# Target attention over a behavioural history: value and output projections applied as two matmuls once per round in place of a folded per-head weight, with the PE, ACT and DVE slot schedule and the drain length adjusted

A Trainium2 kernel in raw Bass, reviewed for correctness before it was run.

## The reference

~~~python
import numpy as np
import jax
import jax.numpy as jnp
def _softmax(x, axis=-1):
    return jax.nn.softmax(x, axis=axis)
def _gelu(x):
    return jax.nn.gelu(x, approximate=True)
def _silu(x):
    return jax.nn.silu(x)
def _sigmoid(x):
    return jax.nn.sigmoid(x)
def _layernorm(x, axis=-1, eps=1e-05):
    m = jnp.mean(x, axis=axis, keepdims=True)
    v = jnp.var(x, axis=axis, keepdims=True)
    return (x - m) / jnp.sqrt(v + eps)
def _scatter_add(tgt, idx, src, axis=0):
    return tgt.at[idx].add(src)
def _segment_sum(src, seg, n):
    return jax.ops.segment_sum(src, seg, n)
kernel_name = 'mk_rec_standalone_d1_rec_r8_dde62c'
def setup_inputs(seed: int=0):
    np.random.seed(seed)
    _w = jnp.asarray
    def _rec_inputs():
        import jax
        import jax.numpy as jnp
        _rk = jax.random.key(seed)
        r_target_item = -9.80646e-05 + 1.00041 * jax.random.normal(jax.random.fold_in(_rk, 1), (2048, 128), jnp.float32)
        r_history_sequence = -9.97791e-05 + 0.999858 * jax.random.normal(jax.random.fold_in(_rk, 2), (2048, 200, 128), jnp.float32)
        r_mask = jax.random.randint(jax.random.fold_in(_rk, 3), (2048, 200), 0, 2, jnp.int32)
        return (r_target_item, r_history_sequence, r_mask)
    r_target_item, r_history_sequence, r_mask = _rec_inputs()
    def _L0_rec_setup():
        import jax, jax.numpy as jnp
        import numpy as np
        B, S, D = (512, 200, 128)
        A, H = (128, 4)
        HD = A // H
        SCALE = HD ** 0.5
        NEG = -1000000000.0
        key = jax.random.key(seed)
        ks = jax.random.split(key, 7)
        return {'target_item': jax.random.normal(ks[0], (B, D), dtype=jnp.float32), 'history_sequence': jax.random.normal(ks[1], (B, S, D), dtype=jnp.float32), 'mask': jax.random.randint(ks[2], (B, S), 0, 2, dtype=jnp.int32), 'W_q': jax.random.normal(ks[3], (D, A), dtype=jnp.float32) / np.sqrt(D), 'W_k': jax.random.normal(ks[4], (D, A), dtype=jnp.float32) / np.sqrt(D), 'W_v': jax.random.normal(ks[5], (D, A), dtype=jnp.float32) / np.sqrt(D), 'W_o': jax.random.normal(ks[6], (A, D), dtype=jnp.float32) / np.sqrt(A)}
    _L0_rec_all = _L0_rec_setup()
    _L0_rec_in = {k: v for k, v in _L0_rec_all.items() if k in ('W_q', 'W_k', 'W_v', 'W_o')}
    del _L0_rec_all
    return {'r_target_item': r_target_item, 'r_history_sequence': r_history_sequence, 'r_mask': r_mask, 'L0_rec_W_q': _L0_rec_in['W_q'], 'L0_rec_W_k': _L0_rec_in['W_k'], 'L0_rec_W_v': _L0_rec_in['W_v'], 'L0_rec_W_o': _L0_rec_in['W_o']}
def reference(r_target_item, r_history_sequence, r_mask, L0_rec_W_q, L0_rec_W_k, L0_rec_W_v, L0_rec_W_o):
    import jax
    import jax.numpy as jnp
    def _L0_rec_ref(target_item, history_sequence, mask, W_q, W_k, W_v, W_o):
        import jax, jax.numpy as jnp
        import numpy as np
        B, S, D = (512, 200, 128)
        A, H = (128, 4)
        HD = A // H
        SCALE = HD ** 0.5
        NEG = -1000000000.0
        b = target_item.shape[0]
        q = (target_item @ W_q).reshape(b, H, HD)
        k = (history_sequence @ W_k).reshape(b, S, H, HD)
        v = (history_sequence @ W_v).reshape(b, S, H, HD)
        scores = jnp.einsum('bhd,bshd->bhs', q, k) / SCALE
        scores = jnp.where(mask[:, None, :] == 0, NEG, scores)
        attn = jax.nn.softmax(scores, axis=-1)
        out = jnp.einsum('bhs,bshd->bhd', attn, v).reshape(b, A)
        return out @ W_o
    y = _L0_rec_ref(r_target_item, r_history_sequence, r_mask, L0_rec_W_q, L0_rec_W_k, L0_rec_W_v, L0_rec_W_o)
    return y
_drawn_inputs = setup_inputs
def setup_inputs(seed=0):
    import zlib
    import numpy as np
    out = dict(_drawn_inputs(seed))
    spreads = {}
    factors = {}
    for name, (base, spread) in spreads.items():
        noise = np.random.default_rng([zlib.crc32(name.encode()), seed]).standard_normal(out[name].shape)
        drawn = base * np.exp(spread * noise) if base else spread * noise
        out[name] = jnp.asarray(drawn.astype(out[name].dtype))
    for name, factor in factors.items():
        out[name] = (out[name] * factor).astype(out[name].dtype)
    return out
~~~

## The kernel before

This version passed the check below.

~~~python
from contextlib import ExitStack
import concourse.bass as bass
from concourse import mybir
ALU = mybir.AluOpType
ACT = mybir.ActivationFunctionType
F32 = mybir.dt.float32
I32 = mybir.dt.int32
def target_attention(nc, target, history, mask, w_q, w_k, w_v, w_o, out):
    B, S, D = history.shape
    P = 128
    H = 4
    HD = D // H
    HALF = S // 2
    SPLIT = 96
    TILES = 4
    PAIR = 2
    QUAD = 4
    STEP = TILES * PAIR
    STEPS = 4
    GROUPS = 4
    GROUP = STEP * STEPS
    SLOTS = STEPS * GROUPS
    ROUND = GROUP * GROUPS
    ROUNDS = B // ROUND
    BANKS = STEP // 2
    LAG_S = 1
    LAG_C = 6
    TAIL = 7
    NEG = 1e9
    INV_SCALE = float(HD) ** -0.5
    assert D == P and H * GROUP == P and HALF <= P and B % ROUND == 0
    history_v = history.rearrange("b (p t) d -> p b (t d)", t=2)
    with ExitStack() as ctx:
        def sb(name, shape, dt=F32):
            return ctx.enter_context(nc.sbuf_tensor(name, shape, dt))
        def ps(name, shape):
            return ctx.enter_context(nc.psum_tensor(name, shape, F32))
        def sem(name):
            return ctx.enter_context(nc.semaphore(name))
        hist = sb("hist", [P, SLOTS, STEP, 2, D])
        hist_t = [sb(f"hist_t{i}", [P, STEP, S]) for i in range(2)]
        u_pad = [sb(f"u_pad{i}", [P, STEPS, TILES, 32]) for i in range(2)]
        p_pad = [sb(f"p_pad{i}", [P, 2, STEPS // 2, TILES, 32]) for i in range(2)]
        x_sb = sb("x_sb", [P, D])
        x_t = sb("x_t", [P, ROUND])
        u_sb = sb("u_sb", [P, ROUND, H])
        pair_sel = sb("pair_sel", [P, PAIR])
        quad_sel = sb("quad_sel", [P, QUAD])
        sel_sum = sb("sel_sum", [P, PAIR])
        mask_sb = [sb(f"mask{g}", [P, S], I32) for g in range(GROUPS)]
        keep = [sb(f"keep{i}", [P, S]) for i in range(2)]
        fill = [sb(f"fill{i}", [P, S]) for i in range(2)]
        half_score = sb("half_score", [P, S])
        full_score = sb("full_score", [P, S])
        kept = sb("kept", [P, S])
        neg_score = sb("neg_score", [P, S])
        neg_max = sb("neg_max", [P, 1])
        probs = sb("probs", [P, S])
        row_sum = sb("row_sum", [P, 1])
        inv_sum = sb("inv_sum", [P, 1])
        quad_inv = sb("quad_inv", [P, QUAD])
        ctx_part = [sb(f"ctx_part{i}", [P, D]) for i in range(QUAD - 1)]
        ctx_sb = sb("ctx_sb", [P, D])
        ctx_t = sb("ctx_t", [P, H, ROUND])
        out_sb = sb("out_sb", [ROUND, D])
        w_in = sb("w_in", [P, 4, P])
        w_t = sb("w_t", [P, 3, P])
        w_head = sb("w_head", [P, H, 2, P])
        ident = sb("ident", [P, P])
        ps_t = [ps(f"ps_t{q}", [P, 512]) for q in range(BANKS)]
        ps_s = ps("ps_s", [P, 512])
        ps_c = ps("ps_c", [P, 512])
        ps_p = ps("ps_p", [P, 512])
        ps_y = ps("ps_y", [P, 512])
        w_loaded = sem("w_loaded")
        x_loaded = sem("x_loaded")
        hist_loaded = [sem(f"hist_loaded{s}") for s in range(SLOTS)]
        mask_loaded = [sem(f"mask_loaded{g}") for g in range(GROUPS)]
        out_stored = sem("out_stored")
        zeroed = sem("zeroed")
        ident_ready = sem("ident_ready")
        u_pad_zero = sem("u_pad_zero")
        p_pad_zero = sem("p_pad_zero")
        w_t_done = sem("w_t_done")
        w_t_copied = sem("w_t_copied")
        w_head_done = sem("w_head_done")
        w_head_act = sem("w_head_act")
        w_head_dve = sem("w_head_dve")
        x_t_done = sem("x_t_done")
        x_t_copied = sem("x_t_copied")
        u_done = sem("u_done")
        u_copied = sem("u_copied")
        banks_done = sem("banks_done")
        even_copied = sem("even_copied")
        odd_copied = sem("odd_copied")
        u_pad_ready = sem("u_pad_ready")
        fill_ready = sem("fill_ready")
        mask_ready = sem("mask_ready")
        scores_done = sem("scores_done")
        sel_ready = sem("sel_ready")
        half_ready = sem("half_ready")
        scores_read = sem("scores_read")
        kept_ready = sem("kept_ready")
        masked = sem("masked")
        max_ready = sem("max_ready")
        exp_done = sem("exp_done")
        inv_ready = sem("inv_ready")
        probs_t_done = sem("probs_t_done")
        p_pad_ready = sem("p_pad_ready")
        ctx_done = sem("ctx_done")
        quad_inv_ready = sem("quad_inv_ready")
        ctx_part_ready = sem("ctx_part_ready")
        ctx_copied = sem("ctx_copied")
        ctx_t_done = sem("ctx_t_done")
        ctx_t_copied = sem("ctx_t_copied")
        out_done = sem("out_done")
        out_copied = sem("out_copied")
        block = ctx.enter_context(nc.Block())
        def wait(eng, semaphore, rnd, per_round, offset):
            count = rnd * per_round + offset
            if isinstance(rnd, int):
                if count > 0:
                    eng.wait_ge(semaphore, count)
            else:
                assert per_round + offset > 0
                eng.wait_ge(semaphore, count)
        def rounds(eng, one_round):
            one_round(0, range(SLOTS), True, False)
            with eng.Fori(1, ROUNDS) as rnd:
                one_round(rnd, range(SLOTS), False, False)
            one_round(ROUNDS, range(TAIL), False, True)
        def pad_columns(pad, shares, width):
            return bass.AP(pad.tensor, pad.offset,
                           [list(pad.ap[0]), [32 * TILES + width, shares], [32, TILES], [1, width]])
        @block.sync
        def _(sp):
            for n, w in enumerate((w_q, w_k, w_v, w_o)):
                sp.dma_start(w_in[:, n, :], w).then_inc(w_loaded, 16)
            def one_round(rnd, slots, first, tail):
                if tail:
                    return
                wait(sp, x_t_done, rnd, 1, 0)
                sp.dma_start(x_sb[:, :], target[bass.ds(rnd * ROUND, ROUND), :]).then_inc(x_loaded, 16)
                for s in slots:
                    gr, k = divmod(s, STEPS)
                    wait(sp, ctx_done, rnd, SLOTS // 2, s // 2 + 1 - SLOTS // 2)
                    for a, b in ((0, SPLIT), (SPLIT, HALF)):
                        sp.dma_start(
                            hist[a:b, s].rearrange("p b t d -> p b (t d)"),
                            history_v[a:b, bass.ds(rnd * ROUND + s * STEP, STEP), :],
                        ).then_inc(hist_loaded[s], 16)
                    if k == 0:
                        wait(sp, mask_ready, rnd, GROUPS, gr + 1 - GROUPS)
                        rows = mask[bass.ds(rnd * ROUND + gr * GROUP, GROUP), :]
                        sp.dma_start(mask_sb[gr][:, :],
                                     rows.unsqueeze(1).broadcast_to([GROUP, H, S])).then_inc(mask_loaded[gr], 16)
            rounds(sp, one_round)
            sp.wait_ge(out_stored, 16 * ROUNDS)
        @block.gpsimd
        def _(pool):
            pool.memset(ident[:, :], 0.0).then_inc(zeroed, 1)
            pool.wait_ge(zeroed, 1)
            pool.affine_select(out=ident[:, :], in_=ident[:, :], compare_op=ALU.not_equal, fill=1.0,
                               base=0, pattern=[[-1, P]], channel_multiplier=1).then_inc(ident_ready, 1)
            for pad in u_pad:
                pool.memset(pad[:, :, :, :], 0.0).then_inc(u_pad_zero, 1)
            def one_round(rnd, slots, first, tail):
                for s in slots:
                    if (s == 2 * STEPS + 1 or (tail and s == TAIL - 1)) and not first:
                        wait(pool, out_copied, rnd, 1, 0)
                        pool.dma_start(out[bass.ds((rnd - 1) * ROUND, ROUND), :],
                                       out_sb[:, :]).then_inc(out_stored, 16)
            rounds(pool, one_round)
        @block.tensor
        def _(pe):
            pe.wait_ge(ident_ready, 1)
            pe.wait_ge(w_loaded, 64)
            for n in range(3):
                mm = pe.transpose(ps_p[:, n * P:(n + 1) * P], w_in[:, n, :], ident[:, :])
            mm.then_inc(w_t_done, 1)
            pe.wait_ge(w_t_copied, 1)
            for h in range(H):
                rows = slice(h * HD, (h + 1) * HD)
                pe.matmul(ps_t[h][:, 0:P], w_t[rows, 0, :], w_t[rows, 1, :], start=True, stop=True)
                pe.matmul(ps_t[h][:, P:2 * P], w_t[rows, 2, :], w_in[rows, 3, :],
                          start=True, stop=True).then_inc(w_head_done, 1)
            def one_round(rnd, slots, first, tail):
                for s in slots:
                    gr, k = divmod(s, STEPS)
                    if s == 0 and not tail:
                        wait(pe, x_loaded, rnd, 16, 16)
                        wait(pe, ctx_t_copied, rnd, PAIR * GROUPS, -2 * PAIR)
                        pe.transpose(ps_y[:, 0:ROUND], x_sb[:, :], ident[:, :]).then_inc(x_t_done, 1)
                    if not tail:
                        wait(pe, hist_loaded[s], rnd, 32, 32)
                        for q in range(BANKS):
                            if first and s == 0:
                                pe.wait_ge(w_head_act if q % 2 == 0 else w_head_dve, 2)
                            wait(pe, even_copied if q % 2 == 0 else odd_copied, rnd, 2 * SLOTS,
                                 2 * (s - 1) + q // 2 + 1)
                            for j in (2 * q, 2 * q + 1):
                                for t in range(2):
                                    at = (j % 2) * S + t * HALF
                                    mm = pe.transpose(ps_t[q][:, at:at + HALF], hist[0:HALF, s, j, t, :],
                                                      ident[0:HALF, 0:HALF])
                            mm.then_inc(banks_done, 1)
                    if s == 0 and not tail:
                        wait(pe, x_t_copied, rnd, 1, 1)
                        wait(pe, p_pad_ready, rnd, 2 * GROUPS, -2)
                        for h in range(H):
                            mm = pe.matmul(ps_p[:, h * ROUND:(h + 1) * ROUND], w_head[:, h, 0, :],
                                           x_t[:, :], start=True, stop=True)
                        mm.then_inc(u_done, 1)
                    if not (first and s < LAG_S) and not (tail and s >= LAG_S):
                        m = (s - LAG_S) % SLOTS
                        mg, mk = divmod(m, STEPS)
                        wait(pe, even_copied, rnd, 2 * SLOTS, 2 * (s - LAG_S + 1))
                        wait(pe, odd_copied, rnd, 2 * SLOTS, 2 * (s - LAG_S + 1))
                        if mk == 0:
                            wait(pe, u_pad_ready, rnd, GROUPS, mg + 1)
                            wait(pe, scores_read, rnd, GROUPS, mg)
                        for g in range(TILES):
                            mm = pe.matmul(ps_s[32 * g:32 * g + 32, 0:PAIR * S], u_pad[mg % 2][:, mk, g, :],
                                           hist_t[m % 2][:, PAIR * g:PAIR * (g + 1), :],
                                           start=(mk == 0), stop=(mk == STEPS - 1))
                        mm.then_inc(scores_done, 1)
                    if k == 1 and not (first and gr == 0) and not (tail and gr > 0):
                        wait(pe, exp_done, rnd, GROUPS, gr)
                        if gr == 0 and not tail:
                            wait(pe, u_copied, rnd, 1, 1)
                        else:
                            wait(pe, p_pad_ready, rnd, 2 * GROUPS, 2 * (gr - 1))
                        for t in range(2):
                            mm = pe.transpose(ps_p[0:HALF, t * P:(t + 1) * P],
                                              probs[:, t * HALF:(t + 1) * HALF], ident[:, :])
                        mm.then_inc(probs_t_done, 1)
                    if k == 1 and not (first and gr < 2):
                        wait(pe, ctx_copied, rnd, GROUPS, gr - 1)
                        if gr == 0 and not tail:
                            wait(pe, x_t_copied, rnd, 1, 1)
                        elif gr == 2:
                            wait(pe, out_copied, rnd, 1, 0)
                        else:
                            wait(pe, ctx_t_copied, rnd, PAIR * GROUPS, PAIR * (gr - 2))
                        pe.transpose(ps_y[:, P:2 * P], ctx_sb[:, :], ident[:, :]).then_inc(ctx_t_done, 1)
                    if s == STEPS + 2 and not first:
                        wait(pe, ctx_t_copied, rnd, PAIR * GROUPS, 0)
                        for h in range(H):
                            mm = pe.matmul(ps_y[:, 2 * P:3 * P], ctx_t[:, h, :], w_head[:, h, 1, :],
                                           start=(h == 0), stop=(h == H - 1))
                        mm.then_inc(out_done, 1)
                    if s % 2 == 0 and not (first and s < LAG_C) and not (tail and s >= LAG_C):
                        m = (s - LAG_C) % SLOTS
                        mg, mk = divmod(m, STEPS)
                        behind = GROUPS if s < LAG_C else 0
                        if mk == 0:
                            wait(pe, p_pad_ready, rnd, 2 * GROUPS, 2 * (mg + 1 - behind))
                            wait(pe, ctx_copied, rnd, GROUPS, mg - behind)
                        for t in range(2):
                            for g in range(TILES):
                                mm = pe.matmul(ps_c[32 * g:32 * g + 32, :],
                                               p_pad[mg % 2][0:HALF, t, mk // 2, g, :],
                                               hist[0:HALF, m:m + 2, PAIR * g:PAIR * (g + 1), t, :],
                                               start=(mk == 0 and t == 0),
                                               stop=(mk == STEPS - 2 and t == 1))
                        mm.then_inc(ctx_done, 1)
            rounds(pe, one_round)
        @block.scalar
        def _(act):
            act.wait_ge(w_t_done, 1)
            act.copy(w_t[:, :, :], ps_p[:, 0:3 * P].rearrange("p (n c) -> p n c", n=3)).then_inc(w_t_copied, 1)
            for h in (0, 2):
                act.wait_ge(w_head_done, h + 1)
                act.copy(w_head[:, h, :, :],
                         ps_t[h][:, 0:2 * P].rearrange("p (n c) -> p n c", n=2)).then_inc(w_head_act, 1)
            def one_round(rnd, slots, first, tail):
                for s in slots:
                    gr, k = divmod(s, STEPS)
                    if s == 0 and not tail:
                        wait(act, x_t_done, rnd, 1, 1)
                        wait(act, u_done, rnd, 1, 0)
                        act.copy(x_t[:, :], ps_y[:, 0:ROUND]).then_inc(x_t_copied, 1)
                    if not tail:
                        for q in (0, 2):
                            wait(act, banks_done, rnd, BANKS * SLOTS, BANKS * s + q + 1)
                            wait(act, scores_done, rnd, SLOTS, s - 1)
                            act.copy(hist_t[s % 2][:, 2 * q:2 * q + 2, :],
                                     ps_t[q][:, 0:2 * S].rearrange("p (j c) -> p j c", j=2)
                                     ).then_inc(even_copied, 1)
                    if s == 0 and not tail:
                        wait(act, u_done, rnd, 1, 1)
                        wait(act, u_pad_ready, rnd, GROUPS, 0)
                        act.copy(u_sb[:, :, :],
                                 ps_p[:, :].rearrange("p (h b) -> p b h", h=H)).then_inc(u_copied, 1)
                    if k == 0 and not (first and gr == 0) and not (tail and gr > 0):
                        wait(act, max_ready, rnd, GROUPS, gr)
                        wait(act, probs_t_done, rnd, GROUPS, gr - 1)
                        wait(act, inv_ready, rnd, GROUPS, gr - 1)
                        act.activation(probs[:, :], neg_score[:, :], ACT.Exp, bias=neg_max[:, 0:1],
                                       scale=-1.0, accum_out=row_sum[:, 0:1]).then_inc(exp_done, 1)
                    if k == 1 and not (first and gr < 2):
                        g_of = (gr - 2) % GROUPS
                        wait(act, ctx_t_done, rnd, GROUPS, gr - 1)
                        if g_of == 0:
                            wait(act, out_done, rnd, 1, 0)
                        of_group = ctx_t[:, :, g_of * GROUP:(g_of + 1) * GROUP]
                        of_group = of_group.rearrange("p h (k g e) -> p e h g k", g=TILES, e=PAIR)
                        turned = ps_y[:, P:2 * P].rearrange("p (g k e h) -> p e h g k", g=TILES, e=PAIR, h=H)
                        for e in range(PAIR):
                            act.copy(of_group[:, e], turned[:, e]).then_inc(ctx_t_copied, 1)
            rounds(act, one_round)
        @block.vector
        def _(dve):
            for pad in p_pad:
                dve.memset(pad[:, :, :, :, :], 0.0).then_inc(p_pad_zero, 1)
            dve.wait_ge(p_pad_zero, 2)
            dve.wait_ge(u_pad_zero, 2)
            dve.wait_ge(ident_ready, 1)
            dve.tensor_reduce(quad_sel[:, :], ident[:, :].rearrange("p (a c h) -> p c a h", c=QUAD, h=H),
                              mybir.AxisListType.XY, ALU.add).then_inc(sel_ready, 1)
            dve.tensor_reduce(sel_sum[:, :], ident[:, :].rearrange("p (a e h) -> p e a h", e=PAIR, h=H),
                              mybir.AxisListType.XY, ALU.add).then_inc(sel_ready, 1)
            dve.wait_ge(sel_ready, 2)
            dve.tensor_scalar(pair_sel[:, :], sel_sum[:, :], -INV_SCALE, None, ALU.mult).then_inc(sel_ready, 1)
            dve.wait_ge(sel_ready, 3)
            for h in (1, 3):
                dve.wait_ge(w_head_done, h + 1)
                dve.tensor_copy(w_head[:, h, :, :],
                                ps_t[h][:, 0:2 * P].rearrange("p (n c) -> p n c", n=2)
                                ).then_inc(w_head_dve, 1)
            def one_round(rnd, slots, first, tail):
                for s in slots:
                    gr, k = divmod(s, STEPS)
                    if not tail:
                        for q in (1, 3):
                            wait(dve, banks_done, rnd, BANKS * SLOTS, BANKS * s + q + 1)
                            wait(dve, scores_done, rnd, SLOTS, s - 1)
                            dve.tensor_copy(hist_t[s % 2][:, 2 * q:2 * q + 2, :],
                                            ps_t[q][:, 0:2 * S].rearrange("p (j c) -> p j c", j=2)
                                            ).then_inc(odd_copied, 1)
                    if k == 0 and not (first and gr == 0) and not (tail and gr > 0):
                        par = (gr - 1) % 2
                        wait(dve, scores_done, rnd, SLOTS, STEPS * gr)
                        wait(dve, mask_ready, rnd, GROUPS, gr)
                        wait(dve, scores_read, rnd, GROUPS, gr - 1)
                        dve.tensor_scalar(half_score[:, :], ps_s[:, 0:S], pair_sel[:, 0:1], None,
                                          ALU.mult).then_inc(half_ready, 1)
                        wait(dve, kept_ready, rnd, GROUPS, gr - 1)
                        wait(dve, half_ready, rnd, GROUPS, gr)
                        dve.scalar_tensor_tensor(full_score[:, :], ps_s[:, S:2 * S], pair_sel[:, 1:2],
                                                 half_score[:, :], ALU.mult,
                                                 ALU.add).then_inc(scores_read, 1)
                        wait(dve, masked, rnd, GROUPS, gr - 1)
                        wait(dve, scores_read, rnd, GROUPS, gr)
                        dve.tensor_tensor(kept[:, :], full_score[:, :], keep[par][:, :],
                                          ALU.mult).then_inc(kept_ready, 1)
                        wait(dve, exp_done, rnd, GROUPS, gr - 1)
                        wait(dve, kept_ready, rnd, GROUPS, gr)
                        dve.tensor_tensor(neg_score[:, :], kept[:, :], fill[par][:, :],
                                          ALU.add).then_inc(masked, 1)
                        wait(dve, masked, rnd, GROUPS, gr)
                        dve.tensor_reduce(neg_max[:, 0:1], neg_score[:, :], mybir.AxisListType.X,
                                          ALU.min).then_inc(max_ready, 1)
                    if k == 0 and not (first and gr < 2):
                        wait(dve, ctx_part_ready, rnd, GROUPS * (QUAD - 1), (QUAD - 1) * (gr - 2))
                        wait(dve, ctx_copied, rnd, GROUPS, gr - 2)
                        wait(dve, inv_ready, rnd, GROUPS, gr - 1)
                        dve.tensor_scalar(quad_inv[:, :], quad_sel[:, :], inv_sum[:, 0:1], None,
                                          ALU.mult).then_inc(quad_inv_ready, 1)
                        wait(dve, quad_inv_ready, rnd, GROUPS, gr - 1)
                        wait(dve, ctx_done, rnd, SLOTS // 2, STEPS // 2 * (gr - 1))
                        dve.tensor_scalar(ctx_part[0][:, :], ps_c[:, 0:D], quad_inv[:, 0:1], None,
                                          ALU.mult).then_inc(ctx_part_ready, 1)
                        for c in range(1, QUAD):
                            last = c == QUAD - 1
                            if last:
                                wait(dve, ctx_t_done, rnd, GROUPS, gr - 2)
                            wait(dve, ctx_part_ready, rnd, GROUPS * (QUAD - 1), (QUAD - 1) * (gr - 2) + c)
                            dve.scalar_tensor_tensor(
                                (ctx_sb if last else ctx_part[c])[:, :], ps_c[:, c * D:(c + 1) * D],
                                quad_inv[:, c:c + 1], ctx_part[c - 1][:, :], ALU.mult, ALU.add,
                            ).then_inc(ctx_copied if last else ctx_part_ready, 1)
                    if k == 1 and not (first and gr == 0) and not (tail and gr > 0):
                        par = (gr - 1) % 2
                        wait(dve, exp_done, rnd, GROUPS, gr)
                        wait(dve, quad_inv_ready, rnd, GROUPS, gr - 1)
                        dve.reciprocal(inv_sum[:, :], row_sum[:, :]).then_inc(inv_ready, 1)
                        wait(dve, ctx_done, rnd, SLOTS // 2, STEPS // 2 * (gr - 2))
                        wait(dve, probs_t_done, rnd, GROUPS, gr)
                        for t in range(2):
                            dve.tensor_copy(
                                pad_columns(p_pad[par][0:HALF, t], STEPS // 2, 16),
                                ps_p[0:HALF, t * P:(t + 1) * P].rearrange("p (g n c) -> p n g c", g=TILES, c=16),
                            ).then_inc(p_pad_ready, 1)
                    if not tail and (s == 0 or (k == 2 and gr < GROUPS - 1)):
                        ug = 0 if s == 0 else gr + 1
                        wait(dve, scores_done, rnd, SLOTS, STEPS * (ug - 1))
                        if s == 0:
                            wait(dve, u_copied, rnd, 1, 1)
                        dve.tensor_copy(
                            pad_columns(u_pad[ug % 2][:, :, :, :], STEPS, 8),
                            u_sb[:, ug * GROUP:(ug + 1) * GROUP, :].rearrange(
                                "p (k g e) h -> p k g (e h)", g=TILES, e=PAIR),
                        ).then_inc(u_pad_ready, 1)
                    if k == 3 and not tail:
                        wait(dve, max_ready, rnd, GROUPS, gr - 1)
                        wait(dve, mask_loaded[gr], rnd, 16, 16)
                        dve.tensor_scalar(fill[gr % 2][:, :].rearrange("p (t q) -> p t q", t=2),
                                          mask_sb[gr][:, :].rearrange("p (q t) -> p t q", t=2),
                                          0.0, NEG, ALU.is_equal, ALU.mult).then_inc(fill_ready, 1)
                        wait(dve, fill_ready, rnd, GROUPS, gr + 1)
                        dve.tensor_scalar(keep[gr % 2][:, :], fill[gr % 2][:, :], 0.5, None,
                                          ALU.is_lt).then_inc(mask_ready, 1)
                    if s == SLOTS - 1 and not first:
                        wait(dve, out_stored, rnd, 16, 0)
                    if s == STEPS + 2 and not first:
                        wait(dve, out_done, rnd, 1, 0)
                        dve.tensor_copy(out_sb[:, :], ps_y[:, 2 * P:3 * P]).then_inc(out_copied, 1)
            rounds(dve, one_round)
_INS = ["r_target_item", "r_history_sequence", "r_mask",
        "L0_rec_W_q", "L0_rec_W_k", "L0_rec_W_v", "L0_rec_W_o"]
def kernel(**inputs):
    import numpy as np
    import concourse.bacc as bacc
    from concourse.bass_utils import run_bass_kernel_spmd
    nc = bacc.Bacc("TRN2", target_bir_lowering=False, num_devices=1)
    arrays, args = {}, []
    for name in _INS:
        a = np.asarray(inputs[name])
        if name == "r_mask":
            a = a.reshape(-1, 4, 4, 2, a.shape[1]).transpose(0, 2, 1, 3, 4).reshape(a.shape)
        a = np.ascontiguousarray(a)
        arrays[name] = a
        args.append(nc.dram_tensor(name, a.shape, mybir.dt.from_np(a.dtype), kind="ExternalInput").ap())
    out = nc.dram_tensor("out", arrays["r_target_item"].shape, F32, kind="ExternalOutput").ap()
    target_attention(nc, *args, out)
    return run_bass_kernel_spmd(nc, [arrays], core_ids=[0]).results[0]["out"]
~~~

## The change

The change stops folding W_v and W_o into one matrix per head. Once per round it multiplies each head's transposed context by that head's 32 columns of W_v, gathers the four results as `values_t`, and applies W_o in a single matmul. The context transposes move from the second slot of a group to the third, the value matmuls run in slot 7, the output matmul and its copy run in slot 8, and `TAIL` grows to 9 so that the drain reaches slot 8. The copy that fills `u_pad` moves ahead of the softmax work on the vector engine, so that the next scores are not held up.

~~~diff
--- before.py
+++ after.py
@@ -24,9 +24,9 @@
     ROUNDS = B // ROUND
     BANKS = STEP // 2
     LAG_S = 1
     LAG_C = 6
-    TAIL = 7
+    TAIL = 9
     NEG = 1e9
     INV_SCALE = float(HD) ** -0.5
     assert D == P and H * GROUP == P and HALF <= P and B % ROUND == 0
     history_v = history.rearrange("b (p t) d -> p b (t d)", t=2)
@@ -63,10 +63,11 @@
         ctx_sb = sb("ctx_sb", [P, D])
         ctx_t = sb("ctx_t", [P, H, ROUND])
         out_sb = sb("out_sb", [ROUND, D])
         w_in = sb("w_in", [P, 4, P])
-        w_t = sb("w_t", [P, 3, P])
-        w_head = sb("w_head", [P, H, 2, P])
+        w_t = sb("w_t", [P, 2, P])
+        w_qk = sb("w_qk", [P, H, P])
+        values_t = sb("values_t", [P, ROUND])
         ident = sb("ident", [P, P])
         ps_t = [ps(f"ps_t{q}", [P, 512]) for q in range(BANKS)]
         ps_s = ps("ps_s", [P, 512])
         ps_c = ps("ps_c", [P, 512])
@@ -82,11 +83,11 @@
         u_pad_zero = sem("u_pad_zero")
         p_pad_zero = sem("p_pad_zero")
         w_t_done = sem("w_t_done")
         w_t_copied = sem("w_t_copied")
-        w_head_done = sem("w_head_done")
-        w_head_act = sem("w_head_act")
-        w_head_dve = sem("w_head_dve")
+        w_qk_done = sem("w_qk_done")
+        w_qk_act = sem("w_qk_act")
+        w_qk_dve = sem("w_qk_dve")
         x_t_done = sem("x_t_done")
         x_t_copied = sem("x_t_copied")
         u_done = sem("u_done")
         u_copied = sem("u_copied")
@@ -112,8 +113,10 @@
         ctx_part_ready = sem("ctx_part_ready")
         ctx_copied = sem("ctx_copied")
         ctx_t_done = sem("ctx_t_done")
         ctx_t_copied = sem("ctx_t_copied")
+        values_done = sem("values_done")
+        values_copied = sem("values_copied")
         out_done = sem("out_done")
         out_copied = sem("out_copied")
         block = ctx.enter_context(nc.Block())
         def wait(eng, semaphore, rnd, per_round, offset):
@@ -174,17 +177,16 @@
         @block.tensor
         def _(pe):
             pe.wait_ge(ident_ready, 1)
             pe.wait_ge(w_loaded, 64)
-            for n in range(3):
+            for n in range(2):
                 mm = pe.transpose(ps_p[:, n * P:(n + 1) * P], w_in[:, n, :], ident[:, :])
             mm.then_inc(w_t_done, 1)
             pe.wait_ge(w_t_copied, 1)
             for h in range(H):
                 rows = slice(h * HD, (h + 1) * HD)
-                pe.matmul(ps_t[h][:, 0:P], w_t[rows, 0, :], w_t[rows, 1, :], start=True, stop=True)
-                pe.matmul(ps_t[h][:, P:2 * P], w_t[rows, 2, :], w_in[rows, 3, :],
-                          start=True, stop=True).then_inc(w_head_done, 1)
+                pe.matmul(ps_t[h][:, 0:P], w_t[rows, 0, :], w_t[rows, 1, :],
+                          start=True, stop=True).then_inc(w_qk_done, 1)
             def one_round(rnd, slots, first, tail):
                 for s in slots:
                     gr, k = divmod(s, STEPS)
                     if s == 0 and not tail:
@@ -194,9 +196,9 @@
                     if not tail:
                         wait(pe, hist_loaded[s], rnd, 32, 32)
                         for q in range(BANKS):
                             if first and s == 0:
-                                pe.wait_ge(w_head_act if q % 2 == 0 else w_head_dve, 2)
+                                pe.wait_ge(w_qk_act if q % 2 == 0 else w_qk_dve, 2)
                             wait(pe, even_copied if q % 2 == 0 else odd_copied, rnd, 2 * SLOTS,
                                  2 * (s - 1) + q // 2 + 1)
                             for j in (2 * q, 2 * q + 1):
                                 for t in range(2):
@@ -207,11 +209,31 @@
                     if s == 0 and not tail:
                         wait(pe, x_t_copied, rnd, 1, 1)
                         wait(pe, p_pad_ready, rnd, 2 * GROUPS, -2)
                         for h in range(H):
-                            mm = pe.matmul(ps_p[:, h * ROUND:(h + 1) * ROUND], w_head[:, h, 0, :],
+                            mm = pe.matmul(ps_p[:, h * ROUND:(h + 1) * ROUND], w_qk[:, h, :],
                                            x_t[:, :], start=True, stop=True)
                         mm.then_inc(u_done, 1)
+                    if k == 2 and not (first and gr < 2):
+                        wait(pe, ctx_copied, rnd, GROUPS, gr - 1)
+                        if gr == 0 and not tail:
+                            wait(pe, x_t_copied, rnd, 1, 1)
+                        elif gr == 2:
+                            wait(pe, out_copied, rnd, 1, 0)
+                        else:
+                            wait(pe, ctx_t_copied, rnd, PAIR * GROUPS, PAIR * (gr - 2))
+                        pe.transpose(ps_y[:, P:2 * P], ctx_sb[:, :], ident[:, :]).then_inc(ctx_t_done, 1)
+                    if s == STEPS + 3 and not first:
+                        wait(pe, ctx_t_copied, rnd, PAIR * GROUPS, 0)
+                        for h in range(H):
+                            mm = pe.matmul(ps_y[h * HD:(h + 1) * HD, 2 * P:3 * P],
+                                           w_in[:, 2, h * HD:(h + 1) * HD], ctx_t[:, h, :],
+                                           start=True, stop=True)
+                        mm.then_inc(values_done, 1)
+                    if s == STEPS + 4 and not first:
+                        wait(pe, values_copied, rnd, 1, 0)
+                        pe.matmul(ps_y[:, 3 * P:4 * P], values_t[:, :], w_in[:, 3, :],
+                                  start=True, stop=True).then_inc(out_done, 1)
                     if not (first and s < LAG_S) and not (tail and s >= LAG_S):
                         m = (s - LAG_S) % SLOTS
                         mg, mk = divmod(m, STEPS)
                         wait(pe, even_copied, rnd, 2 * SLOTS, 2 * (s - LAG_S + 1))
@@ -233,23 +255,8 @@
                         for t in range(2):
                             mm = pe.transpose(ps_p[0:HALF, t * P:(t + 1) * P],
                                               probs[:, t * HALF:(t + 1) * HALF], ident[:, :])
                         mm.then_inc(probs_t_done, 1)
-                    if k == 1 and not (first and gr < 2):
-                        wait(pe, ctx_copied, rnd, GROUPS, gr - 1)
-                        if gr == 0 and not tail:
-                            wait(pe, x_t_copied, rnd, 1, 1)
-                        elif gr == 2:
-                            wait(pe, out_copied, rnd, 1, 0)
-                        else:
-                            wait(pe, ctx_t_copied, rnd, PAIR * GROUPS, PAIR * (gr - 2))
-                        pe.transpose(ps_y[:, P:2 * P], ctx_sb[:, :], ident[:, :]).then_inc(ctx_t_done, 1)
-                    if s == STEPS + 2 and not first:
-                        wait(pe, ctx_t_copied, rnd, PAIR * GROUPS, 0)
-                        for h in range(H):
-                            mm = pe.matmul(ps_y[:, 2 * P:3 * P], ctx_t[:, h, :], w_head[:, h, 1, :],
-                                           start=(h == 0), stop=(h == H - 1))
-                        mm.then_inc(out_done, 1)
                     if s % 2 == 0 and not (first and s < LAG_C) and not (tail and s >= LAG_C):
                         m = (s - LAG_C) % SLOTS
                         mg, mk = divmod(m, STEPS)
                         behind = GROUPS if s < LAG_C else 0
@@ -267,13 +274,12 @@
             rounds(pe, one_round)
         @block.scalar
         def _(act):
             act.wait_ge(w_t_done, 1)
-            act.copy(w_t[:, :, :], ps_p[:, 0:3 * P].rearrange("p (n c) -> p n c", n=3)).then_inc(w_t_copied, 1)
+            act.copy(w_t[:, :, :], ps_p[:, 0:2 * P].rearrange("p (n c) -> p n c", n=2)).then_inc(w_t_copied, 1)
             for h in (0, 2):
-                act.wait_ge(w_head_done, h + 1)
-                act.copy(w_head[:, h, :, :],
-                         ps_t[h][:, 0:2 * P].rearrange("p (n c) -> p n c", n=2)).then_inc(w_head_act, 1)
+                act.wait_ge(w_qk_done, h + 1)
+                act.copy(w_qk[:, h, :], ps_t[h][:, 0:P]).then_inc(w_qk_act, 1)
             def one_round(rnd, slots, first, tail):
                 for s in slots:
                     gr, k = divmod(s, STEPS)
                     if s == 0 and not tail:
@@ -297,13 +303,16 @@
                         wait(act, probs_t_done, rnd, GROUPS, gr - 1)
                         wait(act, inv_ready, rnd, GROUPS, gr - 1)
                         act.activation(probs[:, :], neg_score[:, :], ACT.Exp, bias=neg_max[:, 0:1],
                                        scale=-1.0, accum_out=row_sum[:, 0:1]).then_inc(exp_done, 1)
-                    if k == 1 and not (first and gr < 2):
+                    if s == STEPS + 3 and not first:
+                        wait(act, values_done, rnd, 1, 0)
+                        act.copy(values_t[:, :], ps_y[:, 2 * P:3 * P]).then_inc(values_copied, 1)
+                    if k == 2 and not (first and gr < 2):
                         g_of = (gr - 2) % GROUPS
                         wait(act, ctx_t_done, rnd, GROUPS, gr - 1)
                         if g_of == 0:
-                            wait(act, out_done, rnd, 1, 0)
+                            wait(act, values_done, rnd, 1, 0)
                         of_group = ctx_t[:, :, g_of * GROUP:(g_of + 1) * GROUP]
                         of_group = of_group.rearrange("p h (k g e) -> p e h g k", g=TILES, e=PAIR)
                         turned = ps_y[:, P:2 * P].rearrange("p (g k e h) -> p e h g k", g=TILES, e=PAIR, h=H)
                         for e in range(PAIR):
@@ -323,12 +332,10 @@
             dve.wait_ge(sel_ready, 2)
             dve.tensor_scalar(pair_sel[:, :], sel_sum[:, :], -INV_SCALE, None, ALU.mult).then_inc(sel_ready, 1)
             dve.wait_ge(sel_ready, 3)
             for h in (1, 3):
-                dve.wait_ge(w_head_done, h + 1)
-                dve.tensor_copy(w_head[:, h, :, :],
-                                ps_t[h][:, 0:2 * P].rearrange("p (n c) -> p n c", n=2)
-                                ).then_inc(w_head_dve, 1)
+                dve.wait_ge(w_qk_done, h + 1)
+                dve.tensor_copy(w_qk[:, h, :], ps_t[h][:, 0:P]).then_inc(w_qk_dve, 1)
             def one_round(rnd, slots, first, tail):
                 for s in slots:
                     gr, k = divmod(s, STEPS)
                     if not tail:
@@ -337,8 +344,18 @@
                             wait(dve, scores_done, rnd, SLOTS, s - 1)
                             dve.tensor_copy(hist_t[s % 2][:, 2 * q:2 * q + 2, :],
                                             ps_t[q][:, 0:2 * S].rearrange("p (j c) -> p j c", j=2)
                                             ).then_inc(odd_copied, 1)
+                    if not tail and (s == 0 or (k == 2 and gr < GROUPS - 1)):
+                        ug = 0 if s == 0 else gr + 1
+                        wait(dve, scores_done, rnd, SLOTS, STEPS * (ug - 1))
+                        if s == 0:
+                            wait(dve, u_copied, rnd, 1, 1)
+                        dve.tensor_copy(
+                            pad_columns(u_pad[ug % 2][:, :, :, :], STEPS, 8),
+                            u_sb[:, ug * GROUP:(ug + 1) * GROUP, :].rearrange(
+                                "p (k g e) h -> p k g (e h)", g=TILES, e=PAIR),
+                        ).then_inc(u_pad_ready, 1)
                     if k == 0 and not (first and gr == 0) and not (tail and gr > 0):
                         par = (gr - 1) % 2
                         wait(dve, scores_done, rnd, SLOTS, STEPS * gr)
                         wait(dve, mask_ready, rnd, GROUPS, gr)
@@ -391,18 +408,8 @@
                             dve.tensor_copy(
                                 pad_columns(p_pad[par][0:HALF, t], STEPS // 2, 16),
                                 ps_p[0:HALF, t * P:(t + 1) * P].rearrange("p (g n c) -> p n g c", g=TILES, c=16),
                             ).then_inc(p_pad_ready, 1)
-                    if not tail and (s == 0 or (k == 2 and gr < GROUPS - 1)):
-                        ug = 0 if s == 0 else gr + 1
-                        wait(dve, scores_done, rnd, SLOTS, STEPS * (ug - 1))
-                        if s == 0:
-                            wait(dve, u_copied, rnd, 1, 1)
-                        dve.tensor_copy(
-                            pad_columns(u_pad[ug % 2][:, :, :, :], STEPS, 8),
-                            u_sb[:, ug * GROUP:(ug + 1) * GROUP, :].rearrange(
-                                "p (k g e) h -> p k g (e h)", g=TILES, e=PAIR),
-                        ).then_inc(u_pad_ready, 1)
                     if k == 3 and not tail:
                         wait(dve, max_ready, rnd, GROUPS, gr - 1)
                         wait(dve, mask_loaded[gr], rnd, 16, 16)
                         dve.tensor_scalar(fill[gr % 2][:, :].rearrange("p (t q) -> p t q", t=2),
@@ -412,11 +419,11 @@
                         dve.tensor_scalar(keep[gr % 2][:, :], fill[gr % 2][:, :], 0.5, None,
                                           ALU.is_lt).then_inc(mask_ready, 1)
                     if s == SLOTS - 1 and not first:
                         wait(dve, out_stored, rnd, 16, 0)
-                    if s == STEPS + 2 and not first:
+                    if s == STEPS + 4 and not first:
                         wait(dve, out_done, rnd, 1, 0)
-                        dve.tensor_copy(out_sb[:, :], ps_y[:, 2 * P:3 * P]).then_inc(out_copied, 1)
+                        dve.tensor_copy(out_sb[:, :], ps_y[:, 3 * P:4 * P]).then_inc(out_copied, 1)
             rounds(dve, one_round)
 _INS = ["r_target_item", "r_history_sequence", "r_mask",
         "L0_rec_W_q", "L0_rec_W_k", "L0_rec_W_v", "L0_rec_W_o"]
 def kernel(**inputs):
~~~

## The check

The check is the build for the chip, then a run in the instruction-level simulator with its race detector on. The run must end, and the outputs must be finite and agree with the reference within bounds. The ways it can end:

A. it passes
B. a data race: two accesses to the same memory (SBUF, PSUM or DRAM) that nothing orders, a PSUM bank conflict among them
C. a semaphore race: a wait that different increments can meet, or an increment or clear that is not ordered with a wait and can change what the wait sees
D. deadlock or hang: instructions wait on each other for ever, whether the build finds the cycle, the simulator stops, or the run times out
E. NaN or inf turns up in an output or on the way
F. wrong values: finite, but they differ from the reference by more than the check allows
G. a read of memory that was never written or still holds another tile's data, or an access out of bounds
H. the build refuses the kernel: no space, an operand or instruction that the hardware rules do not allow, or a check of the builder such as low-precision accumulation
I. the chip stops the program with an error

## The review, before the run

**Algebra and operands.** `w_in[:, 2, h*HD:(h+1)*HD]` is [D, 32] and `ctx_t[:, h, :]` is [D, 128]. Their product lands on partitions 32h of `ps_y[:, 2P:3P]`, the same column-tile form that `ps_s` already uses. `values_t` is then [A, b], and multiplying by `w_in[:, 3, :]` gives [b, out]. `w_qk` is the old first half of `w_head`. Safe.

**PSUM.** Eight one-bank tensors, as before. `ps_y` holds x at 0:P, ctx at P:2P, values at 2P:3P and out at 3P:4P. No group accumulates across matmuls there now, so `start=True` clearing bits over the bank does no harm.

**ps_y bank ordering in round r.**
- The x transpose waits for `ctx_t_copied` at 8r-4, which is every earlier copy.
- Slot 2 waits for `x_t_copied`, and slot 6 for 8r-2.
- Slot 7 waits for 8r, slot 8 for `values_copied` r, slot 10 for `out_copied` r, and slot 14 for 8r+2.
- Each PE write therefore follows the last read of the bank. Safe.

**SBUF reuse.**
- `ctx_t` is rewritten in slot 10 after `values_done` r.
- `values_t` is rewritten in slot 7 of the next round. The old output matmul is ordered before it through `out_copied`, then the slot 10 transpose, then `ctx_t_done`.
- `out_sb` is guarded by the `out_stored` wait in slot 15.
- `ctx_sb` waits for `ctx_t_done` at 4r+gr-2, which the slot 4(gr-1)+2 transpose reaches.

**Moved u_pad copy.** It waits for `scores_done` at 16r+4(ug-1). PE has reached that by slot 4(ug-1), so the copy does not block on later work. At slot 0, `u_copied` depends on PE and ACT work that precedes the slot's scores, and otherwise on SP's loads and on DVE work ahead of this copy. Safe.

**The drain.** This place deserves the least trust. `TAIL = 9` adds slots 7 and 8, and slot 8 has gr=2, k=0. Every k==0 condition must therefore be rechecked for gr=2 in the tail.
- PE scores and context matmuls are guarded by `LAG_S` and `LAG_C`.
- ACT's Exp and the DVE masking block carry `not (tail and gr > 0)`.
- The DVE normalisation block carries only `if k == 0 and not (first and gr < 2):`. With `TAIL = 7` it ran at slots 0 and 4, the last two groups. It now also runs at slot 8, for a group that does not exist.

Its waits at rnd=16, gr=2 are:
- `ctx_part_ready` ≥ 192. The groups normalised are 2 + 15·4 + 2 = 64, at three increments each, giving 192. This passes.
- `ctx_copied` ≥ 64. The total is 64. This passes.
- `wait(dve, inv_ready, rnd, GROUPS, gr - 1)` becomes `inv_ready` ≥ 65.

`inv_ready` is incremented once per reciprocal. Round 0 gives 3 (gr 1 to 3), rounds 1 to 15 give 60, and the tail gives 1, because that block carries `not (tail and gr > 0)`. The total is 64, and no instruction can supply the 65th. A later wait in the block is equally impossible: `ctx_done` ≥ 128+2 against a total of 5+120+3 = 128.

The block precedes `if s == STEPS + 4 and not first:` in DVE program order. DVE therefore stops before the last `out_sb` copy. `out_copied` stays at 15 while Pool waits for 16. `out_stored` stays at 240 while SP waits for 256. The run cannot end.

**Anything earlier.** In the looped rounds slot 8 legitimately runs this block: it needs `inv_ready` 4r+1, which slot 5 supplies. No race, unwritten read or build refusal turned up before the tail. The tail transposes at slots 2 and 6 need `ctx_copied` 63 and 64, and both arrive.

A tail guard with gr > 1 on the normalisation block would close this.

Chances: A 2%, B 2%, C 1%, D 92%, E 0%, F 1%, G 1%, H 1%, I 0%.

Forecast: D

## The result

The version deadlocked.

~~~text
DeadlockException: Deadlock detected!
simulate(): machine quiescent with 6 timeline(s) still parked — deadlock:
  core 0 I-2696: parked on SemWait { wait: SyncWait { sync_type: semaphore, id: 150, ant_name: Some("inv_ready"), wait_mode: sem_ge_imm, wait_value: Some(65), wait_reg: None }, receive_overhead_ns: 7 }
  core 0 I-2698: parked on DeviceAcquire { device: Engine { engine: DVE, component: WAIT_STAGE }, role: OTHER, parts: DeviceParts { mask: 65535, mode: 0 } }
  core 0 I-2709: parked on SemWait { wait: SyncWait { sync_type: semaphore, id: 122, ant_name: Some("out_stored"), wait_mode: sem_ge_imm, wait_value: Some(256), wait_reg: None }, receive_overhead_ns: 0 }
  core 0 I-2715: parked on SemWait { wait: SyncWait { sync_type: semaphore, id: 97, ant_name: Some("barrier_Pool_Activation_PE_DVE_SP_release"), wait_mode: sem_ge_imm, wait_value: Some(1), wait_reg: None }, receive_overhead_ns: 4 }
  core 0 I-2717: parked on SemWait { wait: SyncWait { sync_type: semaphore, id: 97, ant_name: Some("barrier_Pool_Activation_PE_DVE_SP_release"), wait_mode: sem_ge_imm, wait_value: Some(1), wait_reg: None }, receive_overhead_ns: 12 }
  core 0 I-390: parked on SemWait { wait: SyncWait { sync_type: semaphore, id: 162, ant_name: Some("out_copied"), wait_mode: sem_ge_imm, wait_value: Some(16), wait_reg: None }, receive_overhead_ns: 8 }
  The program has branches, so an instruction said to be still to come may never run.
  Core 0: DVE is stuck at I-2696 (TensorScalarPtr, kernel.py:385): inv_ready (Sem150) is 64 and must be >= 65. Everything found on this core that adds to it has run; DVE I-2674 (Reciprocal, kernel.py:404) is the last in program order.
  Core 0: PL is stuck at I-390 (DMACopy, kernel.py:174): out_copied (Sem162) is 15 and must be >= 16. DVE I-2708 (TensorCopy, kernel.py:425) would add 1, but comes 7 instructions after I-2696, where DVE is stuck.
  Core 0: ACT is stuck at I-2715 (EventSemaphore, just after kernel.py:309): barrier_Pool_Activation_PE_DVE_SP_release (Sem97) is 0 and must be >= 1. PL I-2724 (EventSemaphore) would add 4, but comes 4 instructions after I-390, where PL is stuck.
  Core 0: SP is stuck at I-2709 (UnconditionalBranch, just after kernel.py:151): out_stored (Sem122) is 240 and must be >= 256. PL I-390 (DMACopy, kernel.py:174) would add 16, but PL is stuck at it.
  Core 0: PE is stuck at I-2717 (EventSemaphore, just after kernel.py:234): barrier_Pool_Activation_PE_DVE_SP_release (Sem97) is 0 and must be >= 1. PL I-2724 (EventSemaphore) would add 4, but comes 4 instructions after I-390, where PL is stuck.
~~~

## The repair

A later version passed the same check. Against the failing version:

~~~diff
--- before.py
+++ after.py
@@ -378,7 +378,7 @@
                         wait(dve, masked, rnd, GROUPS, gr)
                         dve.tensor_reduce(neg_max[:, 0:1], neg_score[:, :], mybir.AxisListType.X,
                                           ALU.min).then_inc(max_ready, 1)
-                    if k == 0 and not (first and gr < 2):
+                    if k == 0 and not (first and gr < 2) and not (tail and gr > 1):
                         wait(dve, ctx_part_ready, rnd, GROUPS * (QUAD - 1), (QUAD - 1) * (gr - 2))
                         wait(dve, ctx_copied, rnd, GROUPS, gr - 2)
                         wait(dve, inv_ready, rnd, GROUPS, gr - 1)
~~~

## Why

**The lines.** The change sets `TAIL = 9`, and `rounds` ends with `one_round(ROUNDS, range(TAIL), False, True)`. The drain now includes slots 7 and 8, which the new value matmuls and the moved output matmul need. Slot 8 has gr = 2 and k = 0, so every ACT and DVE block that starts with `k == 0` is tested in the drain for a third time.

Most of those blocks refuse the drain beyond its first group, through `not (tail and gr > 0)`. The DVE normalisation block carries only `if k == 0 and not (first and gr < 2):`. Under `TAIL = 7` the end of the slot range bounded it. It ran at slots 0 and 4 and normalised the last two groups of the last round. Under `TAIL = 9` it also starts at slot 8, for a group that does not exist.

**The arithmetic.** B is 2048 and ROUND is 128, so the drain runs with rnd = 16. At slot 8 the block's waits are:
- `ctx_part_ready` at 16·12 + 3·0 = 192, which 64 normalised groups with three increments each supply.
- `ctx_copied` at 16·4 + 0 = 64, which the same 64 groups supply.
- `inv_ready` at 16·4 + 1 = 65.

The only increment of `inv_ready` is the `dve.reciprocal` in the k == 1 block, guarded by `not (tail and gr > 0)`. Round 0 gives 3, the fifteen looped rounds give 60, and slot 1 of the drain gives 1. The total is 64. The tool prints the same: `inv_ready (Sem150) is 64 and must be >= 65`, with everything that adds to it already run.

**Order of the stuck engines.** The root is not a cycle but a wait that nothing can meet. In DVE program order the stuck TensorScalarPtr, I-2696, comes first, and the last copy into `out_sb`, I-2708, comes 7 instructions later. That copy would raise `out_copied` from 15 to 16.

Pool's final store, I-390, waits for that 16. SP waits for `out_stored` at 256 and sees 240, because that store never completes. ACT and PE stand at a barrier whose release comes on Pool after I-390. All of them trace back to DVE.

**The repair.** It changes one condition, adding `not (tail and gr > 1)` to the normalisation block. Slots 0 and 4 of the drain still run it, with gr 0 and 1, and wait for `inv_ready` at 63 and 64. Slot 8 skips it, so DVE goes on to `if s == STEPS + 4 and not first:`, makes the sixteenth copy, and Pool and SP finish.

This is a cure. The skipped block had no group left to normalise, and no wait that orders real data is lowered or removed. The repair holds no other line, and the repaired version passed the same check, so the rest of the change stands as written.

**What is not settled.** Supplying a 65th `inv_ready` would not have been enough by the count. The block's wait on `ctx_done` becomes 128 + 2 = 130, while PE gives 5 + 120 + 3 = 128. That path was not run.

## On a chip

The fault would hang a chip as well, because the instructions that raise `inv_ready` run 64 times and DVE waits for 65. The Trainium skill, page "Debugging Trainium Hangs", lists an unsatisfiable set of semaphore waits among the causes of kernel hangs, and the count rests on the code; no run on a chip is shown.

## The review in hindsight

The review was right about the letter, the semaphore and the line. The step that decided it was to translate the new `TAIL` into slots: "slot 8 has gr=2, k=0", followed by a recheck of every k == 0 condition for that pair. That set the one guard without a tail clause beside its neighbours that have one.

It then evaluated the waits in code order with rnd = 16, found that the first two pass, and totalled the reciprocals at 64 against a wait for 65. The tool stopped at exactly that wait. The values it gave for the engines held up behind DVE, 15 of 16 and 240 of 256, also match the message. The guard it proposed is the one the repair uses.

## What to carry to other kernels

When a drain or epilogue is lengthened, list the new trip indices and evaluate every conditional block of every engine at them, including blocks that the change does not touch. A block without its own tail guard may have been bounded only by the old length. For each block that newly runs, compare each wait with the total that the whole program adds to its semaphore; a wait for one more than that total stops its engine, and everything later in that engine's order stops with it.
